# A change to a kernel

A Trainium2 kernel in raw Bass. Each change is traced through the code before it is run; then its result is given, and at the end why.

## The inputs

From the reference program:

~~~python
kernel_name = 'mk_gnn_resnorm_d2_gnn_r32_baa2d3'
~~~

The reference program's inputs, by name, type and shape:

~~~text
x: float32 [3125, 128]
src: int32 [100000]
dst: int32 [100000]
edge_attr_16: float32 [100000, 16]
edge_attr_16_n2: float32 [100000, 16]
L0_gnn_Wq: float32 [128, 64]
L0_gnn_Wang_k: float32 [128, 16]
L0_gnn_Wlin_k: float32 [128, 64]
L0_gnn_W1k: float32 [16, 64]
L0_gnn_b1k: float32 [64]
L0_gnn_W2k: float32 [64, 64]
L0_gnn_Wang_v: float32 [128, 16]
L0_gnn_Wlin_v: float32 [128, 128]
L0_gnn_W1v: float32 [16, 64]
L0_gnn_b1v: float32 [64]
L0_gnn_W2v: float32 [64, 128]
L0_gnn_Wdot: float32 [8, 8]
L0_gnn_Wout: float32 [128, 128]
L1_gnn_W1: float32 [3, 128, 128]
L1_gnn_b1: float32 [3, 128]
L1_gnn_W2: float32 [3, 128, 128]
L1_gnn_b2: float32 [3, 128]
L1_gnn_gamma: float32 [3, 128]
L1_gnn_beta: float32 [3, 128]
~~~

## The kernel

This version passes the check below. Parts that the changes do not touch are left out, as marked.

~~~python
from contextlib import ExitStack
import concourse.bass as bass
from concourse import mybir
F32 = mybir.dt.float32
F16 = mybir.dt.float16
I32 = mybir.dt.int32
BF16 = mybir.dt.bfloat16
ALU = mybir.AluOpType
ACT = mybir.ActivationFunctionType
AX_X = mybir.AxisListType.X
def gnn(nc, x, src, dst, edge_attr, edge_sh, Wq, Wang_k, Wlin_k, W1k, b1k, W2k, Wang_v, Wlin_v, W1v, b1v, W2v,
        Wdot, Wout, L_W1, L_b1, L_W2, L_b2, L_gamma, L_beta, out):
    N, D = x.shape
    E = src.shape[0]
    A = edge_attr.shape[1]
    HID = W1k.shape[1]
    DK = W2k.shape[1]
    HD = Wdot.shape[0]
    H = DK // HD
    L = L_W1.shape[0]
    P = 125
    NB = N // P
    T = E // P
    G = 4
    GE = G * P
    IT = E // (2 * GE)
    CH = 16
    CG = -(-E // (GE * CH))
    CE = CG * GE
    CHH = CH * H
    CUT = 4
    DP = CH * CUT
    DE = CE // CUT
    DF = E // DE
    BUF = 10000
    PIECES = [(0, 4), (4, 7), (7, 10), (10, 13)]
    NC = E // GE
    JA = 2
    GA = JA * P
    NCA = E // GA
    WA = 10
    NWA = -(-N // WA)
    SA = NCA + NWA - 1
    RB = NC + NB - 1
    SB = -(-RB // 16) * 16
    SK = (8, 4)
    QA, QB = SA // SK[0], SB // SK[1]
    PW = NB * WA
    GW = 500 // WA
    NPAIR = SA // 2
    TWO = NPAIR - NC
    RING = 27
    QP = 3
    IDX = [(2, 50), (50, 100), (100, 150), (150, NC)]
    TERMS = 6
    W_PART = (0, 1, 2, 0, 1, 0)
    PW_T = P + 1
    NV = 8
    BIG = -1.0e30
    V1 = D // H + 1
    W = H * V1
    NG = [(g, min(4, NB - g)) for g in range(0, NB, 4)]
    assert N == NB * P and E == IT * 2 * GE and SA == SK[0] * QA and TWO % 2 == 0 and CHH == 128 and CE == CUT * DE and PIECES[-1][1] == CG and GW * WA == 4 * P
    ctx = ExitStack()
    with ctx:
        def sb(name, shape, dt=F32):
            return ctx.enter_context(nc.sbuf_tensor(name, shape, dt))
        def sem(name):
            return ctx.enter_context(nc.semaphore(name))
        def dram(name, shape, dt=F32):
            return nc.dram_tensor(name, shape, dt, kind="Internal").ap()
# ... lines 72 to 76 left out
        DUMMY = 4
# ... lines 78 to 82 left out
        zero_bf = sb("zero_bf", [128, 128], BF16)
        iota_p = sb("iota_p", [128, P], BF16)
        iota_pair_i = sb("iota_pair_i", [128, PW], I32)
        iota_pair = sb("iota_pair", [128, PW], F16)
# ... lines 87 to 95 left out
        W2c = sb("W2c", [2 * HID, DK + D])
        b1c = sb("b1c", [2 * HID, 1])
        Wang_sb = sb("Wang_sb", [D, 2, A])
        Wdot_bd = sb("Wdot_bd", [DK, DK])
        Wout_sb = sb("Wout_sb", [D, D])
        LW1 = sb("LW1", [D, L, D])
        LW2 = sb("LW2", [D, L, D])
        Lvec = sb("Lvec", [D, 4, L])
        eps = sb("eps", [128, 1])
        first_dst = sb("first_dst", [1, NCA], I32)
        start_row = [sb("startA_row", [1, NCA]), sb("startB_row", [1, NC])]
        step_f, c_f, w_f, wn_f, w_min, c_i, w_i = ([sb(f"{name}{k}", [q, SK[k]], dt) for k, q in enumerate((QA, QB))]
                                                   for name, dt in (("step_f", F32), ("c_f", F32), ("w_f", F32), ("wn_f", F32),
                                                                    ("w_min", F32), ("c_i", I32), ("w_i", I32)))
        walkA = sb("walkA", [1, SA], I32)
        goal = sb("goal", [1, SA], I32)
        walkB = sb("walkB", [1, 2, SB], I32)
        mark_mem = sb("mark_mem", [128, (1 + 2 * JA) * SA])
        keep = mark_mem[0:P, 0:SA]
        loA, pairA = (mark_mem[0:P, c:c + JA * SA].rearrange("p (s j) -> p s j", j=JA) for c in (SA, SA + JA * SA))
        dstB = sb("dstB", [P, SB, G])
        flag_f = sb("flag_f", [1, 2])
# ... lines 118 to 134 left out
        bufR = sb("bufR", [128, BUF])
        bufP = sb("bufP", [128, BUF + 2], BF16)
        adj_sb = [alpha_mem[:, 0:GW * PW // 2].bitcast(BF16).rearrange("p (w c) -> p w c", w=GW),
                  bufA[:, 0:GW * PW // 2].bitcast(BF16).rearrange("p (w c) -> p w c", w=GW)]
        rest = bufA[0:P, GW * PW // 2:GW * PW // 2 + 8 * D].rearrange("p (s e) -> p s e", s=2)
        parts = bufP[0:P, 0:NB * 3 * D].rearrange("p (b w f) -> p b w f", b=NB, w=3)
        yk, yv, hidT = (bufA[:, k * 2 * GE:(k + 1) * 2 * GE].rearrange("p (q e) -> p q e", q=2) for k in range(3))
        kt = bufA[0:P, 3000:3000 + RING * G * DK].rearrange("p (r j k) -> p r j k", r=RING, j=G)
        v_mem = bufP[:, 2 * 1280:2 * (1280 + 2 * G * W)].bitcast(F32)
        vo_rows = v_mem.rearrange("p (q e) -> p q e", q=2)
        vo = v_mem[0:P, :].rearrange("p (q j f) -> p q j f", q=2, j=G)
        keep_row, junk_row, late_row = (bufP[0:1, 4900 + 2 * SA * n:4900 + 2 * SA * (n + 1)].bitcast(F32) for n in range(3))
        q_now = bufP[:, 9600:9600 + 2 * QP * DK].rearrange("p (k c) -> p k c", k=2)
        al = bufA[:, 0:CE]
        run = bufR[:, 0:CE]
        pen = bufR[:, BUF - CE // 2 - 1:BUF].bitcast(BF16)[:, 0:CE + 1]
        not_first = mark_mem[:, 0:CE // 2].bitcast(BF16)
        not_last = bufP[:, 0:CE]
        dst_pair = bufR[0:DP, 7850:7850 + DE + 1].bitcast(I32)
        dst_ends = sb("dst_ends", [DP, 2], I32)
        dst_ends_f = sb("dst_ends_f", [DP, 2])
        pen_rows = bufP[0:DP, 0:3 * DE].rearrange("p (w e) -> p w e", w=3)
        tmp = bufA[0:P, 0:NB * D]
        tmp2 = bufA[0:P, 2 * NB * D:3 * NB * D]
        fT = bufR[:, 0:N]
        h1T = bufR[:, N:2 * N]
        h2T = bufR[:, 2 * N:3 * N]
        ohl = bufR[0:P, 0:500].bitcast(BF16).rearrange("p (k t j c) -> p k t j c", k=2, t=2, j=JA)
        ohp = bufR[0:P, 500:1500].bitcast(BF16).rearrange("p (k t j c) -> p k t j c", k=2, t=2, j=JA)
        dl = bufR[:, 1500:2000].bitcast(BF16).rearrange("p (k e) -> p k e", k=2)
        ohT = bufR[0:P, 2000:2500].bitcast(BF16).rearrange("p (k e) -> p k e", k=2)
# ... lines 166 to 196 left out
        bank = [ctx.enter_context(nc.psum_tensor(f"bank{i}", [128, 512], F32)) for i in range(8)]
# ... lines 198 to 210 left out
        s_wangT, s_wang, s_wparts, s_wst = (sem(n) for n in ("s_wangT", "s_wang", "s_wparts", "s_wst"))
        s_xnT, s_xn, s_qT, s_qTc, s_qn, s_qnc, s_qst = (sem(n) for n in ("s_xnT", "s_xn", "s_qT", "s_qTc", "s_qn", "s_qnc", "s_qst"))
        s_attributes, s_x_rows, s_values_st, s_dl, s_q_now = ([sem(f"{n}{q}") for q in range(2)] for n in ("s_attributes", "s_x_rows", "s_values_st", "s_dl", "s_q_now"))
        s_idx_x, s_idx0, s_idx = sem("s_idx_x"), sem("s_idx0"), sem("s_idx")
        s_dl_rows, s_dl_st, s_ohT, s_q_edges, s_reduced, s_half = (sem(n) for n in ("s_dl_rows", "s_dl_st", "s_ohT", "s_q_edges", "s_reduced", "s_half"))
        s_part1, s_rest1, s_part2, s_part3 = (sem(n) for n in ("s_part1", "s_rest1", "s_part2", "s_part3"))
        s_turned, s_hidden, s_edges = (sem(n) for n in ("s_turned", "s_hidden", "s_edges"))
        s_sTc, s_xTc, s_hidc, s_radc = (sem(n) for n in ("s_sTc", "s_xTc", "s_hidc", "s_radc"))
        s_gated, s_values, s_k, s_qk, s_alpha = (sem(n) for n in ("s_gated", "s_values", "s_k", "s_qk", "s_alpha"))
        s_cnt0, s_marked, s_counted, s_taken, s_narrowed, s_dropped = (sem(n) for n in ("s_cnt0", "s_marked", "s_counted", "s_taken", "s_narrowed", "s_dropped"))
        s_adj_st, s_adj_res_st = ([sem(f"{n}{k}") for k in range(2)] for n in ("s_adj_st", "s_adj_res_st"))
        s_afree = sem("s_afree")
        s_dpair0, s_dpair, s_pen_rows, s_pen_st, s_pen, s_not_first, s_not_last = (sem(n) for n in ("s_dpair0", "s_dpair", "s_pen_rows", "s_pen_st", "s_pen", "s_not_first", "s_not_last"))
        s_relaid, s_alT, s_alc, s_ala = (sem(n) for n in ("s_relaid", "s_alT", "s_alc", "s_ala"))
        s_endsd, s_endT, s_carT, s_rowE = (sem(n) for n in ("s_endsd", "s_endT", "s_carT", "s_rowE"))
        s_sub, s_exp, s_eT, s_eTc, s_eTa = (sem(n) for n in ("s_sub", "s_exp", "s_eT", "s_eTc", "s_eTa"))
        s_values_ld = [sem(f"s_values_ld{u}") for u in range(NV)]
        s_onehot, s_weighted, s_product, s_summed = (sem(n) for n in ("s_onehot", "s_weighted", "s_product", "s_summed"))
        s_divided, s_nfT, s_nfc, s_ready = (sem(n) for n in ("s_divided", "s_nfT", "s_nfc", "s_ready"))
# ... lines 230 to 236 left out
        def done(g):
            return g + 3
        def one_ago(g):
            return g + 2
        def two_ago(g):
            return g + 1
        def within(g):
            return not isinstance(g, int) or g < NC
        def two_pairs(g):
            return [(2 * g, 0, g), (2 * g + 1, 1, g)]
        def one_pair(i, q):
            return [(2 * i + q + TWO, q, i + TWO // 2)]
        def by_row(a):
            return a.rearrange("p (r k j h) -> p k j r h", r=CH, k=CG, j=G)
        def pair_bank(b):
            return bank[5 + 2 * b][0:P, :].rearrange("p (j c) -> p j c", j=2)
        NA = [(d * GW, min(GW, NWA - d * GW)) for d in range(-(-NWA // GW))]
        NGRP = len(NG)
        assert len(NA) == NGRP
        LG = [(l, d) for l in range(L) for d in range(NGRP)]
        def back_rows(k, g, m):
            return bank[6 + k % 2][0:P, 0:m * D].rearrange("p (b f) -> p b f", b=m)
# ... lines 259 to 262 left out
        def _(sp):
# ... lines 264 to 304 left out
            sp.wait_ge(s_qnc, len(range(0, NB, 8)) + 1)
            sp.dma_start(q_table.rearrange("b p c -> p b c"), q_rows).then_inc(s_qst, 16)
            sp.wait_ge(s_dl_rows, 1)
            sp.dma_start(local_dst.rearrange("(k q) (j p) -> q k j p", k=SK[1], j=G), dl_rows).then_inc(s_dl_st, 16)
# ... lines 309 to 312 left out
            def one(view, i):
                return view[bass.ds(i, 1)] if not isinstance(i, int) else view[i:i + 1]
            def load_dl(i, q):
                sp.dma_start(dl[:, q, :], one(dl_v, i)[0, q].partition_broadcast(128)).then_inc(s_dl[q], 16)
            def load_q(s, k):
                b = sp.value_load(walkB[0:1, 1, bass.ds(s, 1)], min_val=0, max_val=NB - 1)
                sp.dma_start(q_now[:, k, :], q_table[bass.ds(b, 1)][0]).then_inc(s_q_now[k], 16)
            over_sp = {}
            def put(n, k, t):
                w = sp.value_load(goal[0:1, bass.ds(n, 1)], min_val=0, max_val=NWA + DUMMY - 1)
                sp.dma_start(adj[:, bass.ds(w, 1), :].rearrange("p o c -> p (o c)"), cnt_bf_rows[:, k, t, :]).then_inc(s_adj_st[k], 16)
            def put_rest(n, k, t):
                w = sp.value_load(goal[0:1, bass.ds(n, 1)], min_val=0, max_val=NWA + DUMMY - 1)
                sp.dma_start(adj_res[:, bass.ds(w, 1), :].rearrange("p o c -> p (o c)"), cnt_res_rows[:, k, t, :]).then_inc(s_adj_res_st[k], 16)
            def puts(m, k):
                sp.wait_ge(s_narrowed, m + 3)
                sp.sem_inc(s_pad, 1)
                for t in range(2):
                    put(2 * m + t, k, t)
                with sp.If(over_sp["reg"]):
                    sp.wait_ge(s_dropped, m + 1)
                    sp.sem_inc(s_pad, 1)
                    for t in range(2):
                        put_rest(2 * m + t, k, t)
                sp.sem_inc(s_pad, 1)
            def load_es(i, q):
                sp.dma_start(es[:, q, 0, :, :], one(ea_v, i)[0, q]).then_inc(s_attributes[q], 16)
                sp.dma_start(es[:, q, 1, :, :], one(sh_v, i)[0, q]).then_inc(s_attributes[q], 16)
            def store(i, q):
                sp.wait_ge(s_values, done(2 * i + q))
                sp.sem_inc(s_pad, 1)
                sp.dma_start(one(v_v, i)[0, q], vo_rows[:, q, :]).then_inc(s_values_st[q], 16)
# ... lines 345 to 350 left out
            for q in range(2):
                load_dl(0, q)
            sp.wait_ge(s_qst, 16)
            sp.wait_ge(s_pen_st, 32)
            for r in range(CH):
# ... lines 356 to 359 left out
            over_sp["reg"] = sp.value_load(flag_i[0:1, 0:1], min_val=0, max_val=1)
            sp.wait_ge(s_cnt0, 1)
            for k in range(2):
                sp.dma_start(adj[:, NWA + 2 + k, :], cnt_bf_rows[:, k, 0, :]).then_inc(s_adj_st[k], 16)
                sp.dma_start(adj_res[:, NWA + 2 + k, :], cnt_res_rows[:, k, 0, :]).then_inc(s_adj_res_st[k], 16)
            def next_loads(i, q, g):
                if within(g + 4):
                    sp.wait_ge(s_rest1, g + 3)
                    sp.sem_inc(s_pad, 1)
                    load_es(i + 2, q)
            def next_block(q, s):
                sp.wait_ge(s_q_edges, one_ago(s))
                sp.sem_inc(s_pad, 1)
                load_q(s + 1, 1 - q)
            def next_row(i, q, s):
                sp.wait_ge(s_ohT, done(s))
                sp.sem_inc(s_pad, 1)
                load_dl(i + 1, q)
            def slot(i, q, pairs):
                g = 2 * i + q
                next_block(q, g)
                if not (isinstance(g, int) and g == 0):
                    store(i - 1 + q, 1 - q)
                next_loads(i, q, g)
                for m, k, seen in pairs:
                    if k == 0:
                        puts(m, k)
                next_row(i, q, g)
# ... lines 388 to 414 left out
            load_q(SB - 1, 1)
            sp.wait_ge(s_taken, NPAIR + 2)
            sp.wait_ge(s_alpha, SB - 1)
            for r in range(CH):
# ... lines 419 to 427 left out
            with sp.Fori(0, SB // NV) as i:
                for u in range(0, NV, 2):
                    c = sp.value_load(walkB[0:1, 0, bass.ds(NV * i + u, 1)], min_val=0, max_val=NC - 1)
                    sp.wait_ge(s_weighted, NV * i + u + 1)
                    sp.sem_inc(s_pad, 1)
                    sp.dma_start(v_ring[:, u, :], v_table[bass.ds(c, 1)][0]).then_inc(s_values_ld[u], 16)
            def residue(n):
                w0, nw = NA[n % NGRP]
                with sp.If(over):
                    sp.wait_ge(s_main, n + 1)
                    sp.dma_start(adj_sb[n % 2][:, 0:nw, :], adj_res[:, w0:w0 + nw, :]).then_inc(s_adj_res_ld, 16)
                sp.sem_inc(s_pad, 1)
# ... lines 440 to 474 left out
            def gather_x(q, g, js):
                if js[0] == 0:
                    pool.wait_ge(s_idx_x, g + 1)
                    pool.sem_inc(s_pad, 1)
                for j in js:
                    pool.indirect_dma_start(xg[:, q * G + j, :], None, x,
                                            bass.IndirectOffsetOnAxis(ap=idx_slot[:, q, j:j + 1], axis=0)).then_inc(s_x_rows[q], 16)
            def rest1(q, g):
                pool.wait_ge(s_part1, g + 1)
                pool.tensor_tensor(es_rest[:, q, :, :], es[:, q, :, :, :].rearrange("p w j a -> p (w j) a"),
                                   es_parts[:, q, :, 0, :], ALU.subtract).then_inc(s_rest1, 1)
            def part3(q, g):
                pool.wait_ge(s_part2, g + 1)
                pool.tensor_tensor(es_parts[:, q, :, 5, :], es_rest[:, q, :, :], es_parts[:, q, :, 3, :],
                                   ALU.subtract).then_inc(s_part3, 1)
            def slot(q, g):
                if not (isinstance(g, int) and g == -2):
                    part3(1 - q, g + 3)
                gather_x(q, g + 4, (0, 1))
                rest1(q, g + 4)
                gather_x(q, g + 4, (2, 3))
# ... lines 496 to 519 left out
        def _(act):
# ... lines 521 to 539 left out
            def index_x(i, q, g):
                act.wait_ge(s_turned, two_ago(g))
                act.copy(idx_slot[:, q, :], idx_src[:, bass.ds(g * G, G)]).then_inc(s_idx_x, 1)
            act.wait_ge(s_idx0, 16)
            index_x(0, 0, 0)
            index_x(0, 1, 1)
            def copies(g, q):
                act.wait_ge(s_turned, done(g))
                act.wait_ge(s_gated, two_ago(g))
                act.copy(xT[:, q, :], bank[0][:, 0:GE]).then_inc(s_xTc, 1)
                act.wait_ge(s_hidden, two_ago(g))
                act.copy(sT[:, q, :, :].rearrange("p w (j e) -> p (w j) e", j=G), turned[:, :, 0:P]).then_inc(s_sTc, 1)
            def part1(i, q, g):
                act.wait_ge(s_attributes[q], 32 * i + 32)
                act.wait_ge(s_turned, two_ago(g))
                act.copy(es_parts[:, q, :, 0:3, :],
                         es[:, q, :, :, :].rearrange("p w j a -> p (w j) a").unsqueeze(2).to_broadcast([P, 2 * G, 3, A])).then_inc(s_part1, 1)
            def part2(q, g):
                act.wait_ge(s_rest1, g + 1)
                act.copy(es_parts[:, q, :, 3:5, :],
                         es_rest[:, q, :, :].unsqueeze(2).to_broadcast([P, 2 * G, 2, A])).then_inc(s_part2, 1)
            def relu(g, q):
                act.wait_ge(s_hidden, done(g))
                act.wait_ge(s_edges, two_ago(g))
                act.activation(hidT[:, q, :], bank[1][:, 0:GE], ACT.Relu, bias=b1c[:, 0:1]).then_inc(s_hidc, 1)
            def rads(g, q):
                act.wait_ge(s_edges, done(g))
                act.wait_ge(s_values, two_ago(g))
                for b in range(2):
                    r = act.copy(rad[:, q, 2 * b:2 * b + 2, :], pair_bank(b)[:, :, 0:DK + D])
                r.then_inc(s_radc, 1)
# ... lines 571 to 574 left out
            def put(n, k, t):
                w = act.value_load(goal[0:1, bass.ds(n, 1)], min_val=0, max_val=NWA + DUMMY - 1)
                act.dma_start(adj[:, bass.ds(w, 1), :].rearrange("p o c -> p (o c)"), cnt_bf_rows[:, k, t, :]).then_inc(s_adj_st[k], 16)
            def put_rest(n, k, t):
                w = act.value_load(goal[0:1, bass.ds(n, 1)], min_val=0, max_val=NWA + DUMMY - 1)
                act.dma_start(adj_res[:, bass.ds(w, 1), :].rearrange("p o c -> p (o c)"), cnt_res_rows[:, k, t, :]).then_inc(s_adj_res_st[k], 16)
            def puts(m, k):
                act.wait_ge(s_narrowed, m + 3)
                act.sem_inc(s_pad, 1)
                for t in range(2):
                    put(2 * m + t, k, t)
                with act.If(over):
                    act.wait_ge(s_dropped, m + 1)
                    act.sem_inc(s_pad, 1)
                    for t in range(2):
                        put_rest(2 * m + t, k, t)
                act.sem_inc(s_pad, 1)
            def narrow(m, k, seen):
                act.wait_ge(s_taken, m + 3)
                act.wait_ge(s_adj_st[k], 32 * seen + 16)
                act.copy(cnt_bf[:, k, :, :], cnt[:, k, :, :]).then_inc(s_narrowed, 1)
            def slot(i, q, pairs):
                g = 2 * i + q
                if within(g + 1):
                    relu(g + 1, 1 - q)
                for m, k, seen in pairs:
                    narrow(m, k, seen)
                if within(g + 3):
                    part2(1 - q, g + 3)
                rads(g, q)
                if within(g + 2):
                    copies(g + 2, q)
                if within(g + 4):
                    index_x(i + 2, q, g + 4)
                for m, k, seen in pairs:
                    if k == 1:
                        puts(m, k)
                if within(g + 4):
                    part1(i + 2, q, g + 4)
            act.wait_ge(s_pen_st, 32)
            for q in range(2):
                part1(0, q, q)
                part2(q, q)
            copies(0, 0)
            relu(0, 0)
            act.wait_ge(s_idx, 16 * len(IDX))
            index_x(1, 0, 2)
            part1(1, 0, 2)
            copies(1, 1)
            index_x(1, 1, 3)
            part1(1, 1, 3)
            part2(0, 2)
            slot(0, 0, [])
            slot(0, 1, two_pairs(0))
            with act.Fori(1, TWO // 2) as i:
                for q in range(2):
                    slot(i, q, two_pairs(2 * i + q - 1))
            slot(TWO // 2, 0, two_pairs(TWO - 1))
            slot(TWO // 2, 1, one_pair(TWO // 2, 0))
            with act.Fori(TWO // 2 + 1, IT - 2) as i:
                slot(i, 0, one_pair(i - 1, 1))
                slot(i, 1, one_pair(i, 0))
            for i in (IT - 2, IT - 1):
                slot(i, 0, one_pair(i - 1, 1))
                slot(i, 1, one_pair(i, 0))
            for m, k, seen in one_pair(IT - 1, 1):
                narrow(m, k, seen)
                puts(m, k)
            for q in range(2):
                act.wait_ge(s_values_st[q], 16 * IT)
            act.wait_ge(s_turned, done(NC - 1))
            act.wait_ge(s_taken, NPAIR + 2)
            for r in range(CH):
                act.wait_ge(s_alpha, NC + r + 1)
# ... lines 649 to 653 left out
            def weights(a, b):
                for k in range(a, b):
                    if k % 2 == 1:
                        act.wait_ge(s_eT, k + 1)
                        act.copy(by_row(alpha_em)[:, k], bank[5][0:P, :].rearrange("p (j r h) -> p j r h", j=G, r=CH)).then_inc(s_eTa, 1)
# ... lines 659 to 664 left out
            with act.Fori(0, SB // NV) as i:
                for u in range(1, NV, 2):
                    c = act.value_load(walkB[0:1, 0, bass.ds(NV * i + u, 1)], min_val=0, max_val=NC - 1)
                    act.wait_ge(s_weighted, NV * i + u + 1)
                    act.sem_inc(s_pad, 1)
                    act.dma_start(v_ring[:, u, :], v_table[bass.ds(c, 1)][0]).then_inc(s_values_ld[u], 16)
            def root(n, sd, var, scale):
                act.wait_ge(s_var, n)
                act.activation(sd, var, ACT.Sqrt, bias=eps[0:sd.shape[0], 0:1], scale=scale).then_inc(s_root, 1)
            for k, (g, m) in enumerate(NG):
                act.wait_ge(s_nfT, k + 1)
                act.copy(fT[:, g * P:(g + m) * P], bank[k % 2][:, 0:m * P]).then_inc(s_nfc, 1)
            def roots(n0):
                for k, (g, m) in enumerate(NG):
                    root(n0 + k + 1, sd_b[:, 0, g:g + m], mv_b[:, g:g + m, 1], 1.0)
            def x_copy(k):
                g, m = NG[k]
                act.wait_ge(s_nfT, NGRP + k + 1)
                act.copy(fT[:, g * P:(g + m) * P], bank[2 + k % 2][:, 0:m * P]).then_inc(s_nfc, 1)
            roots(0)
            def split(n0, of, wait, also=None):
                for k in range(NGRP + 1):
                    if k < NGRP:
# ... lines 688 to 698 left out
            for l in range(L):
                for k, (g, m) in enumerate(NG):
                    act.wait_ge(s_mlp1, l * NGRP + k + 1)
                    act.activation(h1T[:, g * P:(g + m) * P], bank[2 + k % 2][:, 0:m * P], ACT.Relu,
                                   bias=Lvec[:, 0, l:l + 1]).then_inc(s_mlp1c, 1)
                    act.wait_ge(s_mlp2, l * NGRP + k + 1)
                    act.activation(h2T[:, g * P:(g + m) * P], bank[4 + k % 2][:, 0:m * P], ACT.Relu,
                                   bias=Lvec[:, 1, l:l + 1]).then_inc(s_mlp2c, 1)
                root(NGRP + l + 1, st1[:, 3:4], bn2[:, 1:2], 1.0)
                if l < L - 1:
# ... lines 709 to 711 left out
        def _(pe):
# ... lines 713 to 769 left out
            def turn(i, q, g, first=False):
                pe.wait_ge(s_x_rows[q], 16 * G * i + 16 * G)
                pe.wait_ge(s_part3, g + 1)
                pe.wait_ge(s_xTc, one_ago(g))
                if not first:
                    pe.wait_ge(s_qk, g - 2)
                pe.wait_ge(s_hidc, one_ago(g))
                for w in range(2):
                    for j in range(G):
                        pe.transpose(turned[:, w * G + j, 0:P], es_parts[:, q, w * G + j, :, :].rearrange("p t a -> p (t a)"),
                                     ident_bf[0:P, 0:P])
                for j in range(G):
                    mm = pe.transpose(bank[0][:, j * P:(j + 1) * P], xg[:, q * G + j, :], ident[0:P, 0:P])
                mm.then_inc(s_turned, 1)
            def features(q, g):
                pe.wait_ge(s_sTc, done(g))
                pe.wait_ge(s_gated, one_ago(g))
                for w in range(2):
                    pe.matmul(bank[2 + w][:, 0:GE], lhsT=W_st[:, 1 + w, :], rhs=sT[:, q, 1, :], start=True, stop=True)
                pe.wait_ge(s_hidc, one_ago(g))
                pe.matmul(bank[1][:, 0:GE], lhsT=W_st[:, 0, :], rhs=sT[:, q, 0, :], start=True, stop=True).then_inc(s_hidden, 1)
            def edges(q, g):
                pe.wait_ge(s_gated, done(g))
                pe.wait_ge(s_hidc, done(g))
                pe.wait_ge(s_values, one_ago(g))
                pe.wait_ge(s_radc, one_ago(g))
                for j in range(G):
                    e = slice(j * P, (j + 1) * P)
                    pe.matmul(pair_bank(j // 2)[:, j % 2, 0:DK + D], lhsT=hidT[:, q, e], rhs=W2c[:, :], start=True, stop=True)
                    pe.matmul(pair_bank(j // 2)[:, j % 2, DK + D:], lhsT=yk[:, q, e], rhs=Wlk[:, :], start=True, stop=True)
                    mm = pe.matmul(bank[6][0:P, j * D:(j + 1) * D], lhsT=yv[:, q, e], rhs=Wlv[:, :], start=True, stop=True)
                mm.then_inc(s_edges, 1)
            def count(m, k):
                pe.wait_ge(s_marked, m + 1)
                pe.wait_ge(s_taken, m + 2)
                for t in range(2):
                    for j in range(JA):
                        mm = pe.matmul(bank[4][0:P, t * PW:(t + 1) * PW], lhsT=ohl[:, k, t, j, :], rhs=ohp[:, k, t, j, :],
                                       start=(j == 0), stop=(j == JA - 1))
                mm.then_inc(s_counted, 1)
            def q_edges(i, k, s, o=bank[0]):
                pe.wait_ge(s_ohT, done(s))
                pe.wait_ge(s_q_now[k], 16 * i + 16)
                for j in range(G):
                    for t in range(QP):
                        mm = pe.matmul(o[0:P, j * DK:(j + 1) * DK], lhsT=ohT[:, k, j * P:(j + 1) * P],
                                       rhs=q_now[0:P, k, t * DK:(t + 1) * DK], start=(t == 0), stop=(t == QP - 1))
                mm.then_inc(s_q_edges, 1)
            def slot(i, q, pairs):
                g = 2 * i + q
                if within(g + 1):
                    features(1 - q, g + 1)
                edges(q, g)
                if within(g + 2):
                    turn(i + 1, q, g + 2, isinstance(g, int) and g == 0)
                m, k, seen = pairs[0]
                count(m, k)
                if within(g + 2):
                    pe.wait_ge(s_xTc, done(g + 2))
                else:
                    pe.wait_ge(s_qk, g)
                q_edges(i, q, g)
                for m, k, seen in pairs[1:]:
                    count(m, k)
            turn(0, 0, 0, True)
            features(0, 0)
            turn(0, 1, 1, True)
            for q in range(2):
                slot(0, q, two_pairs(q))
            with pe.Fori(1, TWO // 2) as i:
                for q in range(2):
                    slot(i, q, two_pairs(2 * i + q))
            with pe.Fori(TWO // 2, IT - 2) as i:
                for q in range(2):
                    slot(i, q, one_pair(i, q))
            for i in (IT - 2, IT - 1):
                for q in range(2):
                    slot(i, q, one_pair(i, q))
            pe.wait_ge(s_hidc, done(NC - 1))
            with pe.Fori(IT, SB // 2) as i:
                for q in range(2):
                    pe.wait_ge(s_qk, 2 * i + q - 1)
# ... lines 852 to 884 left out
            def out_rows(k):
                g, m = NG[k]
                pe.wait_ge(s_nfc, k + 1)
                if k >= 2:
                    pe.wait_ge(s_normed, k - 1)
                for b in range(m):
                    mm = pe.matmul(bank[2 + k % 2][0:P, b * D:(b + 1) * D], lhsT=fT[:, (g + b) * P:(g + b + 1) * P], rhs=Wout_sb[:, :],
                                   start=True, stop=True)
                mm.then_inc(s_qn, 1)
# ... lines 894 to 906 left out
            def products(n, first, some=(0, NB)):
                d = n % NGRP
                o = bank[n % 2][:, 0:NA[d][1] * WA]
                cols = adj_sb[n % 2][0:P, 0:NA[d][1], :].rearrange("p w (b n) -> p b w n", b=NB)
                for b in range(*some):
                    for w in range(3):
                        mm = pe.matmul(o, lhsT=parts[:, b, w, :], rhs=cols[:, b], start=first and b == 0 and w == 0,
                                       stop=False)
                return mm
            def close(n):
                d = n % NGRP
                return pe.matmul(bank[n % 2][:, 0:NA[d][1] * WA], lhsT=zero_bf[0:P, :],
                                 rhs=adj_sb[n % 2][0:P, 0:NA[d][1], 0:WA], start=False, stop=True)
            def mlp1(l, k):
                g, m = NG[k]
                pe.wait_ge(s_h, l * NGRP + k + 1)
                if k >= 2:
                    pe.wait_ge(s_mlp1c, l * NGRP + k - 1)
                pe.matmul(bank[2 + k % 2][:, 0:m * P], lhsT=LW1[:, l, :], rhs=fT[:, g * P:(g + m) * P], start=True, stop=True).then_inc(s_mlp1, 1)
            def mlp2(l, k):
                g, m = NG[k]
                pe.wait_ge(s_mlp1c, l * NGRP + k + 1)
                if k >= 2:
                    pe.wait_ge(s_mlp2c, l * NGRP + k - 1)
                pe.matmul(bank[4 + k % 2][:, 0:m * P], lhsT=LW2[:, l, :], rhs=h1T[:, g * P:(g + m) * P], start=True, stop=True).then_inc(s_mlp2, 1)
            def first_products(l, k):
                n = l * NGRP
                g, m = NG[k]
                if k == 0:
                    pe.wait_ge(s_adj_ld[n % 2], 16 * (n // 2) + 16)
                    if n >= 2:
                        pe.wait_ge(s_h, n - 1)
                pe.wait_ge(s_parts, n + k + 1)
                mm = products(n, True, (g, g + m))
                if k == NGRP - 1:
                    mm.then_inc(s_main, 1)
            def x_turn(k):
                g, m = NG[k]
                pe.wait_ge(s_ready, k + 1)
                if k >= 2:
                    pe.wait_ge(s_nfc, NGRP + k - 1)
                for b in range(m):
                    mm = pe.transpose(bank[2 + k % 2][:, b * P:(b + 1) * P], x_nm[:, g + b, :], ident[0:P, 0:P])
                mm.then_inc(s_nfT, 1)
# ... lines 951 to 991 left out
        def _(dve):
            chain = [0]
            def link(ins):
                chain[0] += 1
                ins.then_inc(s_chain, 1)
                dve.wait_ge(s_chain, chain[0])
            for s in (s_gated, s_values, s_ohT):
                dve.sem_inc(s, 2)
            dve.sem_inc(s_summed, 4)
            dve.sem_inc(s_taken, 2)
            dve.memset(dst_ends[:, :], -1)
            dve.memset(dst_pair, -1).then_inc(s_dpair0, 1)
            dve.memset(zero_bf[:, :], 0.0)
            dve.memset(keep_row[:, :], 0.0)
            dve.memset(deg1, 0.0).then_inc(s_deg0, 1)
            dve.memset(W2c[:, :], 0.0)
            dve.memset(eps[:, :], 1e-5)
            dve.memset(ones[:, :], 1.0)
            dve.memset(Wdot_bd[:, :], 0.0).then_inc(s_zero, 1)
            dve.wait_ge(s_iota, 7)
            dve.tensor_copy(iota_row[:, :], iota_i[:, :])
            dve.tensor_copy(iota_p[:, :], iota_i[:, :])
            dve.tensor_copy(iota_pair[:, :], iota_pair_i[:, :])
            dve.tensor_copy(iota_col[:, :], iota_col_i[:, :])
            dve.wait_ge(s_first_dst, 16)
            C = 12582912.0
            def window(o, of, size, k):
                link(dve.tensor_scalar(o, of, (size - 1) / 2.0, 1.0 / size, ALU.subtract, ALU.mult))
                link(dve.tensor_scalar(o, o, C, None, ALU.add))
                link(dve.tensor_scalar(o, o, C, None, ALU.subtract))
            for k, (size, starts) in enumerate(((WA, first_dst[:, :]), (P, first_dst[:, 0:NCA:NCA // NC]))):
                window(start_row[k][:, :], starts, size, k)
# ... lines 1024 to 1028 left out
            for w, (q, size, last, n) in enumerate(((QA, WA, NWA + SA, NCA), (QB, P, NB - 1, NC))):
                link(dve.tensor_copy(step_f[w][:, :], step_i[w][:, :]))
                for k in range(SK[w]):
                    link(dve.tensor_scalar(junk[0:q, 1:n], startB[w][:, 1:n], step_f[w][:, k:k + 1], None, ALU.is_le))
                    link(dve.reduce_sum(c_f[w][:, k:k + 1], junk[0:q, 1:n], axis=AX_X))
                link(dve.tensor_tensor(w_f[w][:, :], step_f[w][:, :], c_f[w][:, :], ALU.subtract))
# ... lines 1035 to 1108 left out
            def gated(q, g):
                dve.wait_ge(s_xTc, done(g))
                dve.wait_ge(s_hidden, done(g))
                dve.wait_ge(s_edges, two_ago(g))
                dve.tensor_tensor(yk[:, q, :], xT[:, q, :], bank[2][:, 0:GE], ALU.mult)
                dve.tensor_tensor(yv[:, q, :], xT[:, q, :], bank[3][:, 0:GE], ALU.mult).then_inc(s_gated, 1)
            def keys(q, g, b):
                home = kt[:, bass.ds(g % RING, 1), 2 * b:2 * b + 2, :].rearrange("p o j k -> p (o j) k")
                dve.tensor_tensor(home, rad[:, q, 2 * b:2 * b + 2, 0:DK], pair_bank(b)[:, :, DK + D:], ALU.mult).then_inc(s_k, 1)
            def values(i, q):
                if not (isinstance(i, int) and i == 0):
                    dve.wait_ge(s_values_st[q], 16 * i)
                dve.tensor_tensor(vo[:, q, :, :].rearrange("p j (h v) -> p j h v", h=H)[:, :, :, 0:D // H],
                                  rad[:, q, :, DK:].rearrange("p j (h v) -> p j h v", h=H),
                                  bank[6][0:P, :].rearrange("p (j h v) -> p j h v", j=G, h=H), ALU.mult).then_inc(s_values, 1)
            def one_hot(i, q, s):
                dve.wait_ge(s_dl[q], 16 * i + 16)
                dve.wait_ge(s_q_edges, two_ago(s))
                dve.tensor_scalar(ohT[:, q, :], dl[0:P, q, :], iota_col[0:P, :], None, ALU.is_equal).then_inc(s_ohT, 1)
            def chunk_of(s):
                return dve.value_load(walkB[0:1, 0, bass.ds(s, 1)], min_val=0, max_val=NC - 1)
            def scores(s, c, keys_made=None, of=bank[0]):
                dve.wait_ge(s_q_edges, done(s))
                dve.wait_ge(s_k, keys_made or 2 * s + 2)
                dve.tensor_tensor(qk[:, :, :], kt[:, bass.ds(c % RING, 1), :, :].rearrange("p o j k -> p (o j) k"),
                                  of[0:P, 0:G * DK].rearrange("p (j k) -> p j k", j=G), ALU.mult).then_inc(s_qk, 1)
                dve.wait_ge(s_qk, s + 1)
                dve.reduce_sum(part_alpha[:, :], qk[:, :, :].rearrange("p j (h k) -> p (j h) k", h=H), axis=AX_X).then_inc(s_reduced, 1)
            def add_scores(s, c):
                dve.wait_ge(s_reduced, s + 1)
                if not isinstance(s, int) or s >= 1:
                    dve.wait_ge(s_alpha, s)
                o = alpha_em[:, bass.ds(c * (G * H), G * H)]
                dve.tensor_tensor(o, o, part_alpha[:, :], ALU.add).then_inc(s_alpha, 1)
            def alpha(s, keys_made=None, of=bank[0]):
                c = chunk_of(s)
                scores(s, c, keys_made, of)
                add_scores(s, c)
            def mark(m, k):
                dve.wait_ge(s_counted, m + 1)
                for t in range(2):
                    for j in range(JA):
                        dve.tensor_scalar(ohl[:, k, t, j, :], iota_p[0:P, :], loA[:, bass.ds(2 * m + t, 1), j], None, ALU.is_equal)
                        oh_pair = dve.tensor_scalar(ohp[:, k, t, j, :], iota_pair[0:P, :], pairA[:, bass.ds(2 * m + t, 1), j], None, ALU.is_equal)
                oh_pair.then_inc(s_marked, 1)
            def take0(m, k):
                dve.wait_ge(s_counted, m + 3)
                dve.wait_ge(s_narrowed, m + 1)
                dve.wait_ge(s_taken, m + 2)
                dve.scalar_tensor_tensor(out=cnt[:, k, 0, :], in0=cnt[:, 1 - k, 1, :], scalar=keep[:, bass.ds(2 * m, 1)],
                                         in1=bank[4][0:P, 0:PW], op0=ALU.mult, op1=ALU.add).then_inc(s_half, 1)
            def take1(m, k):
                dve.wait_ge(s_half, m + 1)
                dve.scalar_tensor_tensor(out=cnt[:, k, 1, :], in0=cnt[:, k, 0, :], scalar=keep[:, bass.ds(2 * m + 1, 1)],
                                         in1=bank[4][0:P, PW:2 * PW], op0=ALU.mult, op1=ALU.add).then_inc(s_taken, 1)
            def drop(pairs):
                with dve.If(over):
                    for m, k, seen in pairs:
                        dve.wait_ge(s_narrowed, m + 3)
                        dve.wait_ge(s_taken, m + 3)
                        dve.wait_ge(s_adj_res_st[k], 32 * seen + 16)
                        dve.tensor_tensor(cnt_res[:, k, :, :], cnt[:, k, :, :], cnt_bf[:, k, :, :], ALU.subtract).then_inc(s_dropped, 1)
                        dve.wait_ge(s_dropped, m + 1)
                        dve.sem_inc(s_pad, 1)
                dve.sem_inc(s_pad, 1)
# ... lines 1174 to 1177 left out
            dve.memset(vo_rows, 1.0)
            dve.wait_ge(s_qst, 16)
            dve.wait_ge(s_dl_st, 16)
            dve.memset(cnt, 0.0)
            dve.memset(cnt_bf_rows, 0.0)
            link(dve.memset(cnt_res_rows, 0.0))
            dve.sem_inc(s_cnt0, 1)
            def slot(i, q, pairs, before):
                g = 2 * i + q
                if within(g + 1):
                    gated(1 - q, g + 1)
                one_hot(i, q, g)
                for m, k, seen in pairs:
                    mark(m, k)
                if before:
                    drop(before)
                m, k, seen = pairs[0]
                take0(m, k)
                dve.wait_ge(s_radc, done(g))
                keys(q, g, 0)
                take1(m, k)
                keys(q, g, 1)
                values(i, q)
                c = chunk_of(g)
                for m, k, seen in pairs[1:]:
                    take0(m, k)
                scores(g, c)
                for m, k, seen in pairs[1:]:
                    take1(m, k)
                add_scores(g, c)
# ... lines 1208 to 1232 left out
            for q in range(2):
                dve.wait_ge(s_values_st[q], 16 * IT)
            dve.wait_ge(s_counted, NPAIR + 2)
            for a, b in PIECES:
                dve.tensor_copy(relaid[:, a:b].rearrange("p k j r h -> p (k j) r h"),
# ... lines 1238 to 1242 left out
            FIRST, LAST, INNER, LINK = range(4)
# ... lines 1244 to 1261 left out
            def flat(a):
                return a.rearrange("o h r -> o (h r)")
# ... lines 1264 to 1272 left out
            def subtract(a, b):
                e = slice(a * GE, b * GE)
                link(dve.scalar_tensor_tensor(out=run[:, e], in0=not_first[:, e], scalar=carry[:, 0:1], in1=run[:, e], op0=ALU.add, op1=ALU.max))
                link(dve.scalar_tensor_tensor(out=run[:, e], in0=not_last[:, e], scalar=carry[:, 1:2], in1=run[:, e], op0=ALU.add, op1=ALU.max))
                dve.tensor_tensor(al[:, e], al[:, e], run[:, e], ALU.subtract).then_inc(s_sub, 1)
            def weights(a, b):
                for k in range(a, b):
                    if k % 2 == 0:
                        dve.wait_ge(s_eT, k + 1)
                        dve.tensor_copy(by_row(alpha_em)[:, k], bank[4][0:P, :].rearrange("p (j r h) -> p j r h", j=G, r=CH)).then_inc(s_eTc, 1)
# ... lines 1283 to 1289 left out
            def prepare(i, u):
                st = 4 * i + u
                dve.wait_ge(s_product, st + 1)
                dve.tensor_tensor(oh[:, u, :, :], bank[7][0:P, 0:P].unsqueeze(1).to_broadcast([P, G, P]),
                                  dstB[:, bass.ds(st, 1), :].rearrange("p o j -> p (o j)").unsqueeze(2).to_broadcast([P, G, P]),
                                  ALU.is_equal).then_inc(s_onehot, 1)
            def add(i, u, b):
                st = 4 * i + u
                dve.wait_ge(s_summed, st + 4)
                dve.wait_ge(s_product, st + 5)
                o = acc[:, bass.ds(b, 1), :]
                dve.tensor_tensor(o, bank[u][0:P, 0:W].unsqueeze(1), o, ALU.add).then_inc(s_summed, 1)
            def block_of(i, u):
                return dve.value_load(walkB[0:1, 1, bass.ds(4 * i + u, 1)], min_val=0, max_val=NB - 1)
# ... lines 1304 to 1317 left out
            def blocks(a):
                return a.rearrange("p (b f) -> p b f", b=NB)
# ... lines 1320 to 1355 left out
            def residual(k):
                g, m = NG[k]
                dve.wait_ge(s_qn, len(range(0, NB, 8)) + k + 1)
                dve.tensor_tensor(tmp2[:, g * D:(g + m) * D], bank[2 + k % 2][0:P, 0:m * D],
                                  x_nm[:, g:g + m, :].rearrange("p b f -> p (b f)"), ALU.add).then_inc(s_normed, 1)
# ... lines 1361 to 1376 left out
            for l in range(L):
# ... lines 1378 to 1398 left out
                for k in range(NGRP + 1):
                    if k < NGRP:
                        g, m = NG[k]
                        e = slice(g * P, (g + m) * P)
                        dve.tensor_scalar(h2T[:, e], h2T[:, e], bn2[:, 0:1], None, ALU.subtract).then_inc(s_centred, 1)
                    if k == 0:
                        continue
# ... lines 1406 to 1412 left out
            def last_rows(k):
                g, m = NG[k]
                dve.wait_ge(s_backT, (L - 1) * NGRP + k + 1)
                dve.tensor_tensor(blocks(tmp2)[:, g:g + m, :], back_rows(k, g, m), x_nm[:, g:g + m, :], ALU.add).then_inc(s_back, 1)
            layernorm(NGRP, NGRP + L, tmp2, blocks(tmp2), last_rows, (s_back, 0))
_INS = ['x', 'src', 'dst', 'edge_attr_16', 'edge_attr_16_n2', 'L0_gnn_Wq', 'L0_gnn_Wang_k', 'L0_gnn_Wlin_k', 'L0_gnn_W1k',
        'L0_gnn_b1k', 'L0_gnn_W2k', 'L0_gnn_Wang_v', 'L0_gnn_Wlin_v', 'L0_gnn_W1v', 'L0_gnn_b1v', 'L0_gnn_W2v', 'L0_gnn_Wdot',
        'L0_gnn_Wout', 'L1_gnn_W1', 'L1_gnn_b1', 'L1_gnn_W2', 'L1_gnn_b2', 'L1_gnn_gamma', 'L1_gnn_beta']
_OUTS = [((3125, 128), 'float32')]
def kernel(**inputs):
# ... lines 1423 to 1428 left out
    for name in _INS:
        a = _np.ascontiguousarray(inputs[name])
        arrays[f"in_{name}_dram"] = a
        args.append(nc.dram_tensor(f"in_{name}_dram", a.shape, _mybir.dt.from_np(a.dtype), kind="ExternalInput").ap())
    for i, (shape, dtype) in enumerate(_OUTS):
        dt = _mybir.dt.from_np(_np.dtype(dtype))
        args.append(nc.dram_tensor(f"out_{i}_dram", shape, dt, kind="ExternalOutput").ap())
# ... lines 1436 to 1439 left out
~~~

## The check

Each version is built for the chip and then run in the instruction-level simulator with its race detector on. The run must end, and the outputs must be finite and agree with the reference within bounds. A version can fail by a data race, a semaphore race, a deadlock, NaN or inf, wrong values, a read of memory that it has not written, or a refusal by the build. The simulator fills memory that was never written with NaN and refuses most reads of bytes that still belong to an earlier tile.

## Change 1, to the kernel above

~~~diff
--- before.py
+++ after.py
@@ -102,6 +102,7 @@
         LW2 = sb("LW2", [D, L, D])
         Lvec = sb("Lvec", [D, 4, L])
         eps = sb("eps", [128, 1])
+        one_col = sb("one_col", [128, 1])
         first_dst = sb("first_dst", [1, NCA], I32)
         start_row = [sb("startA_row", [1, NCA]), sb("startB_row", [1, NC])]
         step_f, c_f, w_f, wn_f, w_min, c_i, w_i = ([sb(f"{name}{k}", [q, SK[k]], dt) for k, q in enumerate((QA, QB))]
@@ -144,6 +145,7 @@
         vo_rows = v_mem.rearrange("p (q e) -> p q e", q=2)
         vo = v_mem[0:P, :].rearrange("p (q j f) -> p q j f", q=2, j=G)
         keep_row, junk_row, late_row = (bufP[0:1, 4900 + 2 * SA * n:4900 + 2 * SA * (n + 1)].bitcast(F32) for n in range(3))
+        away = bufP[0:P, 4900:5400].rearrange("p (t j c) -> p t j c", t=2, j=JA)
         q_now = bufP[:, 9600:9600 + 2 * QP * DK].rearrange("p (k c) -> p k c", k=2)
         al = bufA[:, 0:CE]
         run = bufR[:, 0:CE]
@@ -217,7 +219,7 @@
         s_turned, s_hidden, s_edges = (sem(n) for n in ("s_turned", "s_hidden", "s_edges"))
         s_sTc, s_xTc, s_hidc, s_radc = (sem(n) for n in ("s_sTc", "s_xTc", "s_hidc", "s_radc"))
         s_gated, s_values, s_k, s_qk, s_alpha = (sem(n) for n in ("s_gated", "s_values", "s_k", "s_qk", "s_alpha"))
-        s_cnt0, s_marked, s_counted, s_taken, s_narrowed, s_dropped = (sem(n) for n in ("s_cnt0", "s_marked", "s_counted", "s_taken", "s_narrowed", "s_dropped"))
+        s_cnt0, s_away, s_placed, s_marked, s_counted, s_taken, s_narrowed, s_dropped = (sem(n) for n in ("s_cnt0", "s_away", "s_placed", "s_marked", "s_counted", "s_taken", "s_narrowed", "s_dropped"))
         s_adj_st, s_adj_res_st = ([sem(f"{n}{k}") for k in range(2)] for n in ("s_adj_st", "s_adj_res_st"))
         s_afree = sem("s_afree")
         s_dpair0, s_dpair, s_pen_rows, s_pen_st, s_pen, s_not_first, s_not_last = (sem(n) for n in ("s_dpair0", "s_dpair", "s_pen_rows", "s_pen_st", "s_pen", "s_not_first", "s_not_last"))
@@ -593,7 +595,16 @@
                 act.wait_ge(s_taken, m + 3)
                 act.wait_ge(s_adj_st[k], 32 * seen + 16)
                 act.copy(cnt_bf[:, k, :, :], cnt[:, k, :, :]).then_inc(s_narrowed, 1)
-            def slot(i, q, pairs):
+            def places(m, k, seen):
+                act.wait_ge(s_counted, m + 1)
+                for t in range(2):
+                    for j in range(JA):
+                        off = act.activation(away[:, t, j, :], iota_p[0:P, :], ACT.Abs, bias=loA[:, bass.ds(2 * m + t, 1), j], scale=-1.0)
+                off.then_inc(s_away, 1)
+                act.wait_ge(s_away, seen + 1)
+                act.activation(ohl[:, k, :, :, :].rearrange("p t j c -> p (t j c)"), away.rearrange("p t j c -> p (t j c)"), ACT.Relu,
+                               bias=one_col[0:P, 0:1], scale=-1.0).then_inc(s_placed, 1)
+            def slot(i, q, pairs, ahead):
                 g = 2 * i + q
                 if within(g + 1):
                     relu(g + 1, 1 - q)
@@ -611,6 +622,9 @@
                         puts(m, k)
                 if within(g + 4):
                     part1(i + 2, q, g + 4)
+                for m, k, seen in ahead:
+                    if k == 1:
+                        places(m, k, seen)
             act.wait_ge(s_pen_st, 32)
             for q in range(2):
                 part1(0, q, q)
@@ -624,19 +638,22 @@
             index_x(1, 1, 3)
             part1(1, 1, 3)
             part2(0, 2)
-            slot(0, 0, [])
-            slot(0, 1, two_pairs(0))
-            with act.Fori(1, TWO // 2) as i:
+            places(*two_pairs(0)[1])
+            slot(0, 0, [], two_pairs(1))
+            slot(0, 1, two_pairs(0), two_pairs(2))
+            with act.Fori(1, TWO // 2 - 1) as i:
                 for q in range(2):
-                    slot(i, q, two_pairs(2 * i + q - 1))
-            slot(TWO // 2, 0, two_pairs(TWO - 1))
-            slot(TWO // 2, 1, one_pair(TWO // 2, 0))
+                    slot(i, q, two_pairs(2 * i + q - 1), two_pairs(2 * i + q + 1))
+            slot(TWO // 2 - 1, 0, two_pairs(TWO - 3), two_pairs(TWO - 1))
+            slot(TWO // 2 - 1, 1, two_pairs(TWO - 2), [])
+            slot(TWO // 2, 0, two_pairs(TWO - 1), one_pair(TWO // 2, 1))
+            slot(TWO // 2, 1, one_pair(TWO // 2, 0), [])
             with act.Fori(TWO // 2 + 1, IT - 2) as i:
-                slot(i, 0, one_pair(i - 1, 1))
-                slot(i, 1, one_pair(i, 0))
+                slot(i, 0, one_pair(i - 1, 1), one_pair(i, 1))
+                slot(i, 1, one_pair(i, 0), [])
             for i in (IT - 2, IT - 1):
-                slot(i, 0, one_pair(i - 1, 1))
-                slot(i, 1, one_pair(i, 0))
+                slot(i, 0, one_pair(i - 1, 1), one_pair(i, 1))
+                slot(i, 1, one_pair(i, 0), [])
             for m, k, seen in one_pair(IT - 1, 1):
                 narrow(m, k, seen)
                 puts(m, k)
@@ -799,8 +816,10 @@
                     pe.matmul(pair_bank(j // 2)[:, j % 2, DK + D:], lhsT=yk[:, q, e], rhs=Wlk[:, :], start=True, stop=True)
                     mm = pe.matmul(bank[6][0:P, j * D:(j + 1) * D], lhsT=yv[:, q, e], rhs=Wlv[:, :], start=True, stop=True)
                 mm.then_inc(s_edges, 1)
-            def count(m, k):
+            def count(m, k, seen):
                 pe.wait_ge(s_marked, m + 1)
+                if k == 1:
+                    pe.wait_ge(s_placed, seen + 1)
                 pe.wait_ge(s_taken, m + 2)
                 for t in range(2):
                     for j in range(JA):
@@ -823,14 +842,14 @@
                 if within(g + 2):
                     turn(i + 1, q, g + 2, isinstance(g, int) and g == 0)
                 m, k, seen = pairs[0]
-                count(m, k)
+                count(m, k, seen)
                 if within(g + 2):
                     pe.wait_ge(s_xTc, done(g + 2))
                 else:
                     pe.wait_ge(s_qk, g)
                 q_edges(i, q, g)
                 for m, k, seen in pairs[1:]:
-                    count(m, k)
+                    count(m, k, seen)
             turn(0, 0, 0, True)
             features(0, 0)
             turn(0, 1, 1, True)
@@ -1006,6 +1025,7 @@
             dve.memset(deg1, 0.0).then_inc(s_deg0, 1)
             dve.memset(W2c[:, :], 0.0)
             dve.memset(eps[:, :], 1e-5)
+            dve.memset(one_col[:, :], 1.0)
             dve.memset(ones[:, :], 1.0)
             dve.memset(Wdot_bd[:, :], 0.0).then_inc(s_zero, 1)
             dve.wait_ge(s_iota, 7)
@@ -1148,7 +1168,8 @@
                 dve.wait_ge(s_counted, m + 1)
                 for t in range(2):
                     for j in range(JA):
-                        dve.tensor_scalar(ohl[:, k, t, j, :], iota_p[0:P, :], loA[:, bass.ds(2 * m + t, 1), j], None, ALU.is_equal)
+                        if k == 0:
+                            dve.tensor_scalar(ohl[:, k, t, j, :], iota_p[0:P, :], loA[:, bass.ds(2 * m + t, 1), j], None, ALU.is_equal)
                         oh_pair = dve.tensor_scalar(ohp[:, k, t, j, :], iota_pair[0:P, :], pairA[:, bass.ds(2 * m + t, 1), j], None, ALU.is_equal)
                 oh_pair.then_inc(s_marked, 1)
             def take0(m, k):
~~~

### Trace

1. The diff in order:
   - adds `one_col` [128,1] F32;
   - adds `away`, a view of `bufP[0:P, 4900:5400]`;
   - adds semaphores `s_away` and `s_placed`;
   - adds ACT `places`, which reads `iota_p`, `loA` and `one_col` and writes `away` and `ohl[:, 1]`;
   - gives ACT `slot` a parameter `ahead`, with a first call before slot(0,0);
   - splits the ACT loops anew;
   - makes PE `count` take `seen` and wait for `s_placed` when k is 1;
   - sets `one_col` with a DVE memset;
   - limits the DVE write of `ohl` in `mark` to k = 0.

2. Constants. N = 3125 gives NB = 25 and NWA = 313. The values CG = 13, CE = 6500 and SA divisible by 8 agree with E = 100000. Then NC = 200, IT = 100, NCA = 400, SA = 712, NPAIR = 356, TWO = 156, TWO//2 = 78. H = 8, W = 136, DK = 64.

3. Value of the new one-hot. `ACT.Abs, bias=loA[...], scale=-1.0` computes |loA - iota|, since the Trainium skill ("ScalarE: Activation LUTs") gives func(scale*in + bias). `iota_p` is 0..124 and the old `is_equal` test needs integers in `loA`. For an in-range value the difference is at most 124, exact in bf16. A larger integer may round but stays at least 1. Relu of 1 - away is 1 at zero distance and 0 elsewhere. These values equal the old ones. Both functions are cheap ones with a precision budget of 1 ULP, so no accuracy question arises.

4. Operand shapes. `loA[:, bass.ds(2*m+t,1), j]` is [P,1] F32, the same pointer form as the DVE scalar it replaces. `one_col[0:P, 0:1]` is [P,1]. `away` holds 2*2*125 = 500 elements, exactly 4900:5400. `ohl[:, 1]` is 500 contiguous bf16. ScalarE may read and write SBUF. All operands start at partition 0. No legality fault shows.

5. Does every odd pair get placed once, with the right `seen`? The call before the slots gives m=1, seen 0. Slot(0,0) gives m=3, seen 1; slot(0,1) gives m=5, seen 2. `Fori(1, 77)` at i=1, q=0 gives two_pairs(3), m=7, seen 3; at i=76, q=1 it gives two_pairs(154), m=309. Slot(77,0) gives two_pairs(155), m=311, seen 155. Slot(77,1) has an empty list. Slot(78,0) gives one_pair(78,1): m = 156+1+156 = 313, seen 156. The last, i=99, gives m=355, seen 177. That is 178 placements with seen 0..177, one for each odd m below 356.

6. Are the `pairs` arguments kept? The old slot(77,0) had two_pairs(153) = TWO-3, and slot(77,1) had two_pairs(154) = TWO-2. Both are printed so. Slot(78,0) still takes two_pairs(155). Nothing is lost.

7. Write after read on `ohl[:, 1]`. `act.wait_ge(s_counted, m + 1)` with count(m) landing at m+3 means count(m-2) is complete. The previous user of k=1 is m-2 in both phases (309 to 311, 311 to 313). For m=313 the wait is 314, which is count(311). Closed by that wait.

8. Reuse of the single `away`. The next Abs could overwrite it while the old Relu reads. Count(m-2) waited `s_placed, seen + 1` for its own seen, so its Relu had completed before `s_counted` reached m+1. Inside one call, `act.wait_ge(s_away, seen + 1)` sits between the fourth Abs and the Relu. The Trainium skill ("TensorE: Matmul & The Clock Gate") calls ACT strict FIFO, though FIFO issue alone is not claimed here as completion order; the increment rides on the last Abs, an engine instruction. The three earlier Abs write disjoint columns ahead of it in the same pipeline. The DVE `mark` signals its writes by its last one in the same way, and for ACT too this rests on in-order completion within the engine.

9. PE read of `ohl[:, 1]`. Count(1) waits `s_placed` >= 1, count(3) waits >= 2, count(355) waits >= 178. Only ACT increments `s_placed`, once per placement. `s_marked` still covers `ohp` for all m and `ohl` for k=0. A count with k=0 reads only half 0, written by DVE. Closed.

10. Deadlock, middle trip g. At the end of ACT slot g, places(2g+3) waits `s_counted` >= 2g+4, which is count(2g+1), the last work of PE slot g. Before it PE needs:
   - features(g+1): `s_sTc` from copies(g+1), in ACT slot g-1;
   - edges(g): `s_hidc` of g and `s_radc` of g-1, both earlier;
   - turn(g+2): `s_part3` g+3, from part2(g+2) in ACT slot g-1;
   - turn(g+2): `s_hidc` of g+1, from relu(g+1) at the head of ACT slot g;
   - `s_xTc` done(g+2): copies(g+2), in ACT slot g before `places`;
   - `s_placed` g+1: placed at the end of ACT slot g-1.

11. DVE's part of that chain. Count(2g+1) also needs `s_taken` >= 2g+3, thus take1(2g). Take0(2g) needs count(2g) and `s_narrowed` 2g+1, which is narrow(2g-2) in ACT slot g, before `places`. Keys between them need `s_radc` done(g), from rads(g), also before. Of the counts, `s_marked` 2g+2 needs none later than count(2g-1). ACT's `puts` may wait `s_dropped`; the drop in DVE comes after marks and before take0, and needs no later placement. No cycle. In the one-pair phase the wait is count(2i+155), in PE slot 2i-1, and the consumer is PE slot 2i+1. Closed with a slot to spare.

12. First trip. `places(*two_pairs(0)[1])` waits `s_counted` >= 2. DVE's mark(1) also waits 2 before any count(1) can run, so an initial 2 is implied; the line is left out. This wait therefore says nothing about DVE's prelude. Who wrote `loA`, `iota_p` and `one_col` before? `iota_p` and `one_col` are early DVE work, and `Wdot_bd`'s memset after `one_col` carries `s_zero`. ACT has passed `s_pen_st` 32, `s_turned` 4, `s_hidden` 3 and `s_idx`. The pen rows come from `pen_rows`, whose name and `s_pen_rows` point to late DVE work, but those lines are left out, as are the writers of `loA`. Whether the `loA` writes precede them cannot be closed from print.

13. Old tenants of the first targets. `away` lies on `keep_row` in partition 0 (4900 up to 6324). A PE reader of it would be covered by `s_turned` >= 4, since the matmul page has MATMULs complete in program order; a DMA reader or DVE reader is not printed. `pen_rows` ends at 3*1625 = 4875, below 4900. `v_mem` ends at 2*(1280+1088) = 4736. `q_now` starts at 9600. `not_last` covers 0:6500 but belongs to the later phase, for which ACT waits `s_taken` NPAIR+2, implying all counts and so all placements. The printed views leave 4900:5400 free in the loop. `ohl[:, 1]` sits in `bufR` columns 250:500; a prelude tenant, if any, is unseen.

14. Space and semaphores. One [128,1] tile adds a few bytes; the printed semaphores come to about a hundred. The total cannot be formed from print.

15. Weighing. Count, values, reuse and liveness all close. The riskiest new access is the first ACT read of `loA` (and first write over `keep_row`), which runs ahead of DVE's slot 0; `act.wait_ge(s_pen_st, 32)` with `s_turned` and `s_hidden` is the likely line that closes it, though its DVE side is left out. A data race there is the main alternative. The forecast is a pass, with that reserve.

Verdict before the run: it passes the check (chance of passing: 64 in 100).

### Result

The version failed with a data race.

~~~text
RaceCondition: Single-core race (core 0)
WRITE(bufR) without proper synchronization with prior op READ(bufR) that updates s_qst to 16, but this WRITE only waited on s_qst >= 0. The prior op is SDMA packets on HWDGE queue of SP (qSPDynamicHW) engines 0,1,2,3,4,5,6,7,8,9,10,11,12,13,14,15 (#45 on engine 0).
Prior Instruction I-105 :  SP DMACopy wait:S[s_qnc]>=5 out=[dt.bfloat16@q_table_set:[[192, 128], [24576, 25], [1, 192]]] in=[dt.bfloat16@bufR_set:[[20000, 128], [192, 25], [1, 192]]] queue=qSPDynamicHW mode=Copy oob_is_err=True cce_op=AluOpType.bypass single_packet=False ant_dge_precooked=True  update:S[s_qst]+=16
Current Instruction I-2113 : ACT Activation wait:S[s_away]>=1 out=[dt.bfloat16@bufR_set+500:[[20000, 125], [1, 500]]] in=[dt.bfloat16@bufP_set+4900:[[10002, 125], [1, 500]], dt.float32@one_col_set:[[1, 125], [1, 1]], -1, 0] func=ActivationFunctionType.Relu  update:S[s_placed]++1
~~~

## Trying a fix

The current instruction is ACT's Relu in `places`: its output starts at bf16 element 500 of `bufR`, which is fp32 column 250, so it writes `ohl[:, 1]`. The prior one is SP's `q_table` store from `q_rows`, which reads 25 * 192 = 4800 bf16 elements from the row's start, and so covers elements 500 to 999. It adds 16 to `s_qst`. DVE waits for `s_qst` and `s_dl_st` before its slots, which protected its own writes of `ohl`. The change moved half 1 to ACT, and its first call, `places(*two_pairs(0)[1])`, runs with no such wait. ACT has to see the store complete. Waiting once before that call covers every later placement. `s_dl_st` joins it as in DVE; the place of `dl_rows` is not printed, so that part is a precaution.

~~~diff
--- before.py
+++ after.py
@@ -639,4 +639,6 @@
             part1(1, 1, 3)
             part2(0, 2)
+            act.wait_ge(s_qst, 16)
+            act.wait_ge(s_dl_st, 16)
             places(*two_pairs(0)[1])
             slot(0, 0, [], two_pairs(1))
~~~

At 16, `s_qst` says that all of the store has finished reading `bufR`, so the first Relu and all later ones follow it. Both semaphores have one printed increment of 16, and DVE already takes the same waits before its slots, so a deadlock is unlikely. The remaining risk is a second unseen prelude tenant or a writer of `loA`, though the first Abs calls drew no message. A pass is likely. Chance of passing: 85 in 100.

The patched version passed the check.

The run confirms that the race is gone and that neither new wait blocks; it was not run on a chip. The `s_qst` wait cures the fault. The `s_dl_st` wait rests on a guess at the left-out place of `dl_rows`, was not tested alone, and adds order that no message asked for. The change stays whole.

## Why change 1 failed

A compute engine's write over a DMA's source must be ordered after that DMA's completion, here by its own wait or through a chain of others; the message treats the unordered overwrite as a race. Before the change, DVE's one-time `dve.wait_ge(s_qst, 16)` protected the write. The Trainium skill ("DMA: Bandwidth & Descriptors") says only the full 16 means all data has landed, so the source has been read. On a chip, a late store could put one-hot bytes into `q_table`.

The trace in hindsight. Step 13 left the deciding question open. It placed `ohl[:, 1]` in `bufR` columns 250:500 and then ended with "a prelude tenant, if any, is unseen", without looking for the guard that DVE's old write enjoyed. Step 12 had already found that the first `s_counted` wait "says nothing about DVE's prelude", yet asked only who wrote `loA`, `iota_p` and `one_col`. It never asked what DVE had waited for before its first `mark`.

In the failing version nothing printed on the ACT queue waits for `s_qst`, and the printed signals behind ACT's `s_turned`, `s_hidden` and `s_idx` waits give no path to it. Step 15 then offered `act.wait_ge(s_pen_st, 32)` as the likely closing line, though no printed line ties it to the query store.

Step 15 did name a race at the first placement, but on `loA` and `keep_row`. The patched version keeps both accesses and no race was reported there, though its new waits stand before them too. The counts in steps 5 to 8 hold. Step 15's claim that reuse closes does not: step 7 closed `ohl[:, 1]` only against earlier pairs, and step 13 had left its prelude tenant open.

Step 12's starting value of 2 is right, but `mark(1)` alone does not imply it, since count(0) could have raised `s_counted` to 2. That it is at least 2 follows from `take0(0)`, which waits for 3 while count(1) waits for `take1(0)`, so only count(0) can supply the step from 2 to 3.

To carry over. When a write moves to another engine, list every wait that stood before its first execution on the old engine, one-time waits before the loop included. For each that guards the bytes written, find on the new engine the same wait or another chain that gives the same order. A loop wait that its semaphore's starting value already meets orders nothing on the first trip, if that value was given by a `sem_inc` before the giving engine had waited for anything or drained.
